# A change to a kernel

A Trainium2 kernel in Tile. Each change is traced through the code before it is run; then its result is given, and at the end why.

## The inputs

From the reference program:

~~~python
kernel_name = 'mk_conv_attn_hybrid_d2_conv_nchw384_2a8d00'
~~~

The reference program's inputs, by name, type and shape:

~~~text
x: float32 [8, 384, 32, 32]
L0_conv_qkv_w: float32 [384, 1152]
L0_conv_qkv_b: float32 [1152]
L0_conv_proj_w: float32 [384, 384]
L0_conv_proj_b: float32 [384]
L0_conv_mlp_w1: float32 [2, 192]
L0_conv_mlp_b1: float32 [192]
L0_conv_mlp_w2: float32 [192, 8]
L0_conv_mlp_b2: float32 [8]
L1_attn_qkv_w: float32 [1152, 384]
L1_attn_proj_w: float32 [384, 384]
L1_attn_proj_b: float32 [384]
L1_ffn_W1: float32 [1536, 384]
L1_ffn_b1: float32 [1536]
L1_ffn_W2: float32 [384, 1536]
L1_ffn_b2: float32 [384]
~~~

## The kernel

This version passes the check below. Parts that the changes do not touch are left out, as marked.

~~~python
from contextlib import ExitStack
import concourse.bass as bass
import concourse.tile as tile
from concourse import bass_isa, mybir
from concourse._compat import with_exitstack
from concourse.bass import ts
from concourse.masks import make_identity
F32 = mybir.dt.float32
F32R = mybir.dt.float32r
AF = mybir.ActivationFunctionType
ALU = mybir.AluOpType
AX = mybir.AxisListType
PSUM = bass.MemoryType.PSUM
DRAM = bass.MemoryType.DRAM
P = 128
QP = P // 2
B, C, IH, IW = 8, 384, 32, 32
N = IH * IW
KC = C // P
MT = N // P
HALF = 512
NH = N // HALF
H0, D0 = 8, 48
S0 = 64
# ... lines 25 to 43 left out
CUT = 4096.0
MASK = -4096
INT = mybir.dt.int32
class _Later:
    def __init__(self):
        self.due = []
    def after(self, steps, work):
        self.due.append([steps, work])
    def step(self):
        for d in self.due:
            d[0] -= 1
        ready = [d for d in self.due if d[0] <= 0]
        self.due = [d for d in self.due if d[0] > 0]
        for d in ready:
            d[1]()
# ... lines 59 to 62 left out
    held = []
# ... lines 64 to 69 left out
BLOCKS = [(pair, s) for pair in range(KC) for s in range(2)]
BLOCKS1 = [(0, 1), (0, 0), (1, 1), (2, 1), (1, 0), (2, 0)]
def _masked(nc, out, of):
    nc.vector.tensor_single_scalar(out.bitcast(INT), of.bitcast(INT), MASK, op=ALU.bitwise_and)
def _mixed(nc, out, low, high):
    nc.vector.scalar_tensor_tensor(out, low, -CUT, high, ALU.mult, ALU.add)
def _cut_weights(nc, k, w, tile, there):
    parts = {}
# ... lines 78 to 82 left out
    def high():
        parts[0] = tile("ch")
        _masked(nc, parts[0], w)
        store(0)
    def low():
        parts[1] = tile("cl")
        nc.vector.tensor_sub(parts[1], w, parts[0])
    def mixed():
        parts[2] = tile("cd")
        _mixed(nc, parts[2], parts[1], parts[0])
        store(2)
# ... lines 94 to 97 left out
class _Cut:
# ... lines 99 to 101 left out
        self.slots = [
            t[:, at : at + size] for t in tiles for at in range(0, t.shape[1] - size + 1, size)
        ]
    def load(self, n):
        pair, s = self.blocks[n]
        self.nc.sync.dma_start(
            self.slots[n % len(self.slots)].bitcast(F32),
            self.there[s * KC + pair].rearrange("p i k c -> p (i k c)"),
        )
    def products(self, n, i, out, part):
        w = self.slots[n % len(self.slots)].rearrange("p (i k c) -> p i k c", i=3, k=KC)
        for k in range(KC):
            for h in range(NH):
                self.nc.tensor.matmul(
                    out[:, h], w[:, i, k], part[k][:, ts(h, HALF)],
                    start=(k == 0 and i != 1), stop=(k == KC - 1 and i != 0),
                )
class _Shared:
    def __init__(self, tc, ctx):
        nc = tc.nc
        self.pool = ctx.enter_context(tc.tile_pool(name="s_pool", bufs=1))
        self.ps = ctx.enter_context(tc.tile_pool(name="s_ps", bufs=4, space=PSUM))
# ... lines 124 to 127 left out
    def mm2(self, name):
        return self.ps.tile([P, NH, HALF], F32, tag="p", name=name)
# ... lines 130 to 133 left out
class _Weights:
    def __init__(self, tc, ins, ready, there, shared):
        self.nc, self.ins, self.ready, self.shared = tc.nc, ins, ready, shared
        self.there = there
    def load(self, here, mean):
        self.w = here.rearrange("p (k c) -> p k c", k=KC)
        self.mean = mean
        self.nc.scalar.dma_start(
            self.w, self.ins["L1_attn_qkv_wT"].rearrange("(k p) c -> p k c", p=P)
        )
    def add(self):
        for k in range(1, KC):
            self.nc.gpsimd.tensor_add(self.mean, self.w[:, 0] if k == 1 else self.mean, self.w[:, k])
    def means(self):
        self.sums = []
        for at in range(0, 3 * C, 2 * HALF):
            pm = self.shared.mm2(f"cm{at}")
            n = min(2 * HALF, 3 * C - at)
            for h in range(-(-n // HALF)):
                w = min(HALF, n - h * HALF)
                cols = slice(at + h * HALF, at + h * HALF + w)
                self.nc.tensor.matmul(
                    pm[:, h, :w], self.shared.ones, self.mean[:, cols], start=True, stop=True
                )
            self.sums.append((at, n, pm.rearrange("p h q -> p (h q)")))
    def take(self):
        for at, n, pm in self.sums:
            self.nc.vector.tensor_scalar_mul(self.mean[:, at : at + n], pm[:, :n], 1.0 / C)
    def subtract(self, k):
        self.nc.gpsimd.tensor_sub(self.w[:, k], self.w[:, k], self.mean)
    def heads(self, k):
        nc = self.nc
        w = self.w[:, k, 0 : 2 * C].rearrange("p (h d) -> p h d", d=D1)
        hm = self.shared.pool.tile([P, 2 * H1], F32, tag="hm", name=f"hm{k}")
        nc.vector.tensor_reduce(hm, w, AX.X, ALU.add)
        nc.gpsimd.tensor_scalar(hm, hm, 1.0 / D1, 1.0, ALU.mult, ALU.mult)
# ... lines 170 to 173 left out
        at = k * 3 * C
# ... lines 175 to 177 left out
class _Start:
    def __init__(self, tc, ready, x1, shared):
        self.nc, self.ready, self.x1, self.shared = tc.nc, ready, x1, shared
    def load_weights(self):
        w = self.shared.weights("wqkv")
        self.nc.sync.dma_start(w, self.ready)
        self.wqkv = w.rearrange("p (k c) -> p k c", k=KC)
    def load_image(self):
        self.image = self.shared.image("bx0")
        self.nc.sync.dma_start(self.image, self.x1[0].rearrange("(k p) n -> p k n", p=P))
def _layer0(tc, ins, x1, sums, shared, weights, beside):
# ... lines 189 to 191 left out
    kept = keep.enter_context(tc.tile_pool(name="a_kept", bufs=1, side="right"))
    with ExitStack() as ctx:
        const = ctx.enter_context(tc.tile_pool(name="a_const", bufs=1))
        qkp = ctx.enter_context(tc.tile_pool(name="a_qk", bufs=NP0))
        ep = ctx.enter_context(tc.tile_pool(name="a_e", bufs=9))
        small = ctx.enter_context(tc.tile_pool(name="a_small", bufs=2))
        dram = keep.enter_context(tc.tile_pool(name="a_dram", bufs=2, space=DRAM))
        mm2 = shared.mm2
        rsqrt = shared.rsqrt
        def etile(name, shape=(P, N), dtype=F32):
            return ep.tile(list(shape), dtype, tag="e", name=name)
        def flat2(t):
            return t.rearrange("p h q -> p (h q)")
        later = _Later()
        over = kept.tile([P, 1], F32, tag="over", name="over")
        nc.gpsimd.memset(over, -1.0)
        SP = S0 - D0
        v = const.tile([P, MT, H0, S0], F32, tag="v", name="v")
# ... lines 210 to 214 left out
        rel = etile("rel")
        w1 = const.tile([P, HID], F32, tag="w1", name="w1")
        b1 = const.tile([HC, 2], F32, tag="b1", name="b1")
        w2 = const.tile([HC, 2, QT], F32, tag="w2", name="w2")
        b2 = const.tile([P, 1], F32, tag="b2", name="b2")
# ... lines 220 to 234 left out
        table = dram.tile([H0, NREL], F32, tag="table", name="table", bufs=1)
        def load(b):
            t = shared.image(f"xn{b}")
            for k in range(KC):
                nc.sync.dma_start(t[:, k], x[b, ts(k, P)].rearrange("p h w -> p (h w)"))
            return t
        first = load(0)
        grow = const.tile([P, H0, GW, IW], F32, tag="grow", name="grow")
        assert FR == S0 - D0
        whole = shared.weights("w0")
        plain, spare = whole[:, 0 : KC * 2 * C], whole[:, KC * 2 * C : KC * 2 * C + 2 * C]
        wqk = plain.rearrange("p (k s h d) -> p k s h d", k=KC, s=2, d=S0)
        wv = const.tile([P, KC, C], F32, tag="wv", name="wv")
        bq = const.tile([P, NF0], F32, tag="bq", name="bq")
        bqk = const.tile([P, 2, NF0], F32, tag="bqk", name="bqk")
        bv = const.tile([P, C], F32, tag="bv", name="bv")
# ... lines 251 to 264 left out
        def place_weights_qk():
            whole = 2 * NF0 * D0
            for s in range(2):
                nc.vector.tensor_copy(
                    wqk[:, :, s, :, 0:D0],
                    raw[:, :, s, 0:whole].rearrange("p k (h d) -> p k h d", d=D0),
                )
                for j in range(2):
                    at = whole + j * D0
                    nc.vector.tensor_copy(
                        wqk[:, :, s, j::2, D0:S0],
                        raw[:, :, s, at : at + D0].rearrange("p k (c d) -> p k c d", d=FR),
                    )
        def load_bias_qk():
            with nc.allow_non_contiguous_dma(reason="a bias, once"):
                for j in range(2):
                    for row, n, at, step in (
                        (j * S0, D0, j * D0, 2 * D0),
                        (j * S0 + D0, FR, (2 * NF0 + j) * D0, FR),
                    ):
                        for s in range(2):
                            nc.sync.dma_start(
                                bqk[row : row + n, s],
                                bass.AP(
                                    qkv_b.tensor, qkv_b.offset + s * C + at, [[1, n], [step, NF0]]
                                ),
                            )
        def load_weights_v_out():
            nc.sync.dma_start(wv, qkv_w[:, 2 * C : 3 * C].rearrange("(k p) c -> p k c", p=P))
            nc.sync.dma_start(bv, qkv_b[2 * C : 3 * C].partition_broadcast(P))
            pw = ins["L0_conv_proj_w"]
            for j in range(2):
                last = (2 * NF0 + j) * D0
                for row, n, at, step in (
                    (j * S0 + SP, D0, j * D0, 2 * D0),
                    (j * S0, FR, last, FR),
                ):
                    nc.sync.dma_start(
                        wp[row : row + n],
                        bass.AP(
                            pw.tensor, pw.offset + at * C, [[C, n], [step * C, NF0], [1, C]]
                        ),
                    )
                nc.sync.dma_start(wl[j * S0 + SP : (j + 1) * S0], pw[last : last + D0])
# ... lines 309 to 312 left out
        def hidden(r):
            hids = {}
            for k in range(2):
                for a in range(2):
                    ph = mm2(f"ph{r}{k}{a}")
# ... lines 318 to 323 left out
                    hid = etile(f"hid{r}{k}{a}", (HC, 2, HALF))
# ... lines 325 to 330 left out
        tiny = const.tile([P, 2], F32, tag="tiny", name="tiny")
        nc.gpsimd.memset(tiny, 0.0)
        def table_part(r, hids):
            pb = mm2(f"pb{r}")
# ... lines 335 to 340 left out
            part = etile(f"part{r}", (P, HALF))
            nc.vector.tensor_scalar_add(backwards(part[:, HALF - 1 : HALF], HALF), pb[:, 0], b2)
            for g in range(P // QT):
                at = g * QN + r * HALF
                n = min(HALF, NREL - at)
                nc.sync.dma_start(
                    table[:, NREL - at - n : NREL - at],
                    part[g * QT : g * QT + H0, HALF - n : HALF],
                )
        def grow_load(h, c, staged):
            run = (WR - 1) * RW + IW
            wide = oT[:, staged, 0 : WR * RW] if staged else etile(f"wide{h}_{c}", (P, WR * RW))
# ... lines 353 to 359 left out
        def grow_turn(h, c, wide):
            last = (WR - 1) * RW + IW - 1
            turned = backwards(wide[:, last : last + 1], (RW, WR), IW)
            if c % 2 == 0:
                nc.scalar.copy(grow[:, h, ts(c, WR), :], turned)
            else:
                nc.vector.tensor_copy(grow[:, h, ts(c, WR), :], turned)
        def group_norm(b, xn):
            stats = small.tile([P, KC, NH, 6], F32, tag="gst", name=f"gst{b}")
            there = dram.tile([C, NH * 6], F32, tag="there", name=f"there{b}")
            back = dram.tile([C, 2], F32, tag="back", name=f"back{b}")
# ... lines 371 to 374 left out
            def measure(k):
                for h in range(NH):
                    nc.vector.bn_stats(stats[:, k, h, :], xn[:, k, ts(h, HALF)])
# ... lines 378 to 387 left out
            def scatter():
                nc.vector.bn_aggr(mv, gs)
                nc.gpsimd.tensor_scalar(mv[:, 1:2], mv[:, 1:2], 1e-5, 0.0, ALU.add, ALU.add)
                nc.gpsimd.tensor_tensor(mv[:, 1:2], mv[:, 1:2], rsqrt[:GROUPS], ALU.pow)
                nc.gpsimd.tensor_scalar(
                    mv[:, 0:1], mv[:, 0:1], mv[:, 1:2], -1.0, ALU.mult, ALU.mult
# ... lines 394 to 401 left out
            def apply(k):
                if b == 0:
                    nc.vector.tensor_scalar(
                        xn[:, k, :], xn[:, k, :], sc[:, k, 1:2], sc[:, k, 0:1], ALU.mult, ALU.add
                    )
                elif b > 1:
                    nc.gpsimd.tensor_scalar(
                        xn[:, k, :], xn[:, k, :], sc[:, k, 1:2], sc[:, k, 0:1], ALU.mult, ALU.add
                    )
                else:
                    nc.scalar.activation(
                        xn[:, k, :], xn[:, k, :], AF.Identity, scale=sc[:, k, 1:2],
# ... lines 414 to 419 left out
        def project_qk(b, xn):
            qk = {
                pair: qkp.tile([P, 2, N], F32, tag="qk", name=f"qk{b}_{pair}") for pair in range(NP0)
            }
            for pair in range(NF0):
                t = qk[pair]
                for s in range(2):
                    pq = mm2(f"pq{b}_{pair}_{s}")
                    for k in range(KC):
                        for h in range(NH):
                            nc.tensor.matmul(
                                pq[:, h],
                                wqk[:, k, s, 2 * pair : 2 * pair + 2, :].rearrange(
                                    "p h d -> p (h d)"
                                ),
                                xn[:, k, ts(h, HALF)],
                                start=(k == 0), stop=(k == KC - 1),
                            )
                    bias = bqk[:, s, pair : pair + 1]
                    if s == 0:
                        nc.vector.tensor_scalar(
                            t[:, s], flat2(pq), bias, D0**-0.5, ALU.add, ALU.mult
                        )
                    else:
                        nc.scalar.activation(t[:, s], flat2(pq), AF.Identity, bias=bias)
                    later.step()
                for j in range(2):
                    nc.sync.dma_start(
                        qk[NF0][j * S0 + pair * FR : j * S0 + (pair + 1) * FR],
                        t[j * S0 + D0 : (j + 1) * S0],
                    )
# ... lines 451 to 462 stand in the diff
                return self.qk[pair]
            def high(self, k):
# ... lines 465 to 476 stand in the diff
                self.parts[1].append(t)
            def mixed(self, k):
# ... lines 479 to 491 stand in the diff
                    bias=bq[:, pair : pair + 1] if s == 0 else bqk[:, s, pair : pair + 1],
                )
                nc.vector.scalar_tensor_tensor(
                    t, flat2(ps[0]), by * (1.0 + 1.0 / CUT), t, ALU.mult, ALU.add
                )
                last = self.tile(NF0)
                for j in range(2):
                    nc.sync.dma_start(
                        last[j * S0 + pair * FR : j * S0 + (pair + 1) * FR, s],
# ... lines 501 to 508 stand in the diff
                        nc.tensor.matmul(
                            pv[:, i, 0:C], xn[:, k, ts(2 * m2 + i, P)], wv[:, k, :],
                            start=(k == 0), stop=(k == KC - 1),
                        )
                for i in range(2):
                    nc.vector.tensor_add(
                        v[:, 2 * m2 + i, :, SP:S0],
                        pv[:, i, 0:C].rearrange("p (h d) -> p h d", d=D0),
                        bv.rearrange("p (h d) -> p h d", d=D0),
                    )
                later.step()
        acc = {}
        def scores(b, qk, u, weigh):
            pair, h, m2 = u
            s = [mm2(f"s{b}_{pair}_{h}_{m2}_{j}") for j in range(2)]
            for i in range(2):
                for c in range(2):
                    for j in range(2):
                        rows = slice(j * S0, j * S0 + D0)
                        nc.tensor.matmul(
                            s[j][ts(c, QP), i], qk[pair][rows, 1, ts(4 * m2 + 2 * i + c, QP)],
                            qk[pair][rows, 0, ts(h, HALF)], start=True, stop=True,
                        )
            finish = weigh()
            w0 = GW - IH - QROWS * 2 * m2 + h * IH // NH
            es = []
            for j in range(2):
                e = etile(f"e{b}_{pair}_{h}_{m2}_{j}")
                near = grow[:, 2 * pair + j, w0, 0:1]
                nc.vector.tensor_add(
# ... lines 539 to 542 left out
                es.append(e)
# ... lines 544 to 546 left out
        def weigh(b, u, es):
            pair, h, m2 = u
            if m2 == 0:
                acc[b, pair] = mm2(f"o{b}_{pair}_{h}")
            po = acc[b, pair]
            for i in range(2):
                for r in range(2):
                    keys = ts(r, QP)
                    for j in range(2):
                        nc.tensor.matmul(
                            po[ts(j, S0), r], v[keys, 2 * m2 + i, 2 * pair + j, :],
                            es[j][keys, ts(i, HALF)], start=(m2 == 0 and i == 0),
                            stop=(m2 == MT // 2 - 1 and i == 1),
                        )
            if m2 < MT // 2 - 1:
                return None
            o = oT[:, pair, ts(h, HALF)]
            nc.scalar.copy(o, po[:, 0])
# ... lines 565 to 569 left out
        def divide(b, pair):
            o = oT[:, pair]
            sd = dram.tile([2, N], F32, tag="sd", name=f"sd{b}_{pair}")
            rd = dram.tile([2, N], F32, tag="rd", name=f"rd{b}_{pair}")
            mine = sums[:, b, pair]
            inv = kept.tile([P, 2 * N // P], F32, tag="inv", name=f"inv{b}_{pair}", bufs=2)
            for j in range(2):
                nc.sync.dma_start(sd[j : j + 1], oT[j * S0 : j * S0 + 1, pair])
# ... lines 578 to 583 left out
            later.after(2, keep_inverse)
            rb = []
            def spread():
                rb.append(kept.tile([P, N], F32, tag="rb", name=f"rb{b}_{pair}"))
                for j in range(2):
                    nc.sync.dma_start(rb[0][ts(j, S0)], rd[j].partition_broadcast(S0))
                later.after(2, multiply)
            def multiply():
                nc.gpsimd.tensor_mul(o, o, rb[0])
                if b == B - 1:
                    if pair < NF0:
                        for j in range(2):
                            nc.gpsimd.memset(oT[j * S0 : j * S0 + SP, pair], 0.0)
                elif pair == NF0:
                    for c in range(NF0):
                        for j in range(2):
                            row = j * S0 + SP + c * FR
                            nc.sync.dma_start(
                                oT[j * S0 : j * S0 + SP, c], oT[row : row + FR, pair]
                            )
            later.after(2 if pair == NF0 else 3, spread)
        pps = {}
        def products(b, m, pairs):
            if (b, m) not in pps:
                pps[b, m] = mm2(f"pp{b}_{m}")
            for k in pairs:
                for h in range(NH):
                    nc.tensor.matmul(
                        pps[b, m][:, h], (wp[:, k] if k < NF0 else wl)[:, ts(m, P)],
                        oT[:, k, ts(h, HALF)],
                        start=(k == 0), stop=(k == (NF0 if b == B - 1 else NF0 - 1)),
                    )
        def residuals(b, temp):
            res = []
            for m in range(KC):
                res.append(temp(f"res{b}_{m}"))
                nc.sync.dma_start(res[m], x[b, ts(m, P)].rearrange("p h w -> p (h w)"))
            return res
        def project_out(b, res, pairs):
            for m in range(KC):
                products(b, m, pairs)
                nc.vector.scalar_tensor_tensor(
                    res[m], flat2(pps[b, m]), bp[:, m : m + 1], res[m], ALU.add, ALU.add
                )
                nc.sync.dma_start(x1[b][ts(m, P), :], res[m])
        units = [
            (pair, h, m2) for pair in range(NP0) for h in range(NH) for m2 in range(MT // 2)
        ]
        stages = group_norm(0, first)
# ... lines 633 to 642 left out
        later.after(1, lambda: table_part(1, hids[1]))
        nc.scalar.activation(tiny[:, 1:2], tiny[:, 0:1], AF.Exp)
        weights.load(*early)
        for at, work in (
            (2, weights.add), (4, weights.means), (5, weights.take), *(
                (at + k, lambda k=k, work=work: work(k))
                for at, work in ((5, weights.subtract), (7, weights.heads)) for k in range(KC)
            ), (10, weights.store),
        ):
            later.after(at, work)
        parts = [(h, c) for h in range(H0) for c in range(4)]
        waiting = []
        def grow_loads(n, staged=None):
            for _ in range(n):
                part = parts.pop(0)
                waiting.append((*part, grow_load(*part, staged)))
        def grow_turns(n):
            for _ in range(n):
                grow_turn(*waiting.pop(0))
        for i, n in enumerate((3, 3, 3, 2, 2, 1, 1, 1)):
            later.after(i + 4, lambda n=n: grow_turns(n))
            later.after(i + 2, lambda n=n: grow_loads(n))
        for i in range(len(parts) // 2):
            later.after(i + (13 if i < 9 else 12), lambda: grow_turns(1))
            at = 1 + i % NF0 if i < 12 else 2 + i % 2
            later.after(i + 10, lambda at=at: grow_loads(1, at))
        qk = project_qk(0, first)
        project_v(0, first)
        nc.gpsimd.tensor_scalar(bq, bqk[:, 0], D0**-0.5, 1.0, ALU.mult, ALU.mult)
        for k in range(KC):
            stages = _cut_weights(
                nc, k, plain[:, ts(k, 2 * C)],
                lambda name, k=k: (
                    spare if name == "ch" else plain[:, ts(k, 2 * C)] if name == "cl"
                    else cut_tile(f"{name}0{k}")
                ),
                cut,
# ... lines 680 to 685 stand in the diff
                done = held.pop(0) if len(held) == LAG else None
                held.append(
                    (u, scores(b, qk, u, lambda: weigh(b, *done) if done else None))
                )
                if i == (12 if b == 0 else 1) and b + 1 < B:
                    xn = load(b + 1)
                    for at, stage in zip(
                        (5, 6, 7, 10, 13, *((14, 15) if b == 0 else (13, 13))),
                        group_norm(b + 1, xn),
                    ):
                        later.after(at, stage)
                if i == 3 and b > 0:
                    project_out(b - 1, residuals(b - 1, etile), range(NF0))
                if b == B - 1:
                    for at, work in beside:
                        if at == i:
                            work()
                later.step()
                if i == 28 and b == 0:
                    cuts = _Cut(
                        nc, cut, BLOCKS,
                        shared.pool.tile([P, KC * 3 * C], F32R, tag="w", name="wc"),
                    )
                    for n in range(BB):
                        cuts.load(n)
                if b in (1, 2, 3) and i == 12:
                    t = cut_tile(f"cw{b}")
                    weights.load_part(b - 1, t)
                    for at, stage in enumerate(
                        weights.cut(
                            b - 1, t, lambda name, b=b, t=t: t if name == "cl" else cut_tile(f"{name}1{b}")
# ... lines 717 to 726 stand in the diff
                    finish()
            if b + 1 == B:
                while held:
# ... lines 730 to 754 stand in the diff
        later.finish()
    def load_rest(temp):
        rest.extend(residuals(B - 1, temp))
    def finish():
        project_out(B - 1, rest, range(NF0, NP0))
        keep.close()
    rest = []
    return load_rest, finish
def _range_check(tc, sums, flag, temp):
    nc = tc.nc
    every = sums.rearrange("p b n c -> p (b n c)")
    good, bad = [], []
    def over():
        good.append(temp("good"))
        nc.vector.tensor_scalar(good[0], every, 1e-20, None, ALU.is_ge)
    def under():
        nc.vector.tensor_scalar(every, every, 1e30, None, ALU.is_le)
    def worst():
        nc.vector.tensor_scalar(good[0], good[0], -1.0, 1.0, ALU.mult, ALU.add)
        bad.extend((temp("bad"), temp("worst")))
        nc.vector.tensor_reduce(bad[0][:, 0:1], good[0], AX.X, ALU.max)
        nc.gpsimd.partition_all_reduce(
            bad[1][:, 0:1], bad[0][:, 0:1], P, bass_isa.ReduceOp.max
        )
    return [
        over, under, lambda: nc.vector.tensor_mul(good[0], good[0], every), worst,
        lambda: nc.vector.tensor_copy(flag, bad[1][:, 0:1]),
    ]
def _layer0_shifted(tc, ins, x1):
    nc = tc.nc
    x = ins["x"]
    with ExitStack() as ctx:
        const = ctx.enter_context(tc.tile_pool(name="g_const", bufs=1))
        ident = const.tile([P, P], F32, tag="ident", name="ident")
        make_identity(nc, ident)
        gn_eps = const.tile([P, 1], F32, tag="gn_eps", name="gn_eps")
        nc.vector.memset(gn_eps, 1e-5)
        gmat = const.tile([P, KC, C], F32, tag="gmat", name="gmat")
        nc.sync.dma_start(gmat, ins["gmat"].rearrange("(k p) c -> p k c", p=P))
        wqk = const.tile([P, KC, 2, H0, S0], F32, tag="wqk", name="wqk")
        wv = const.tile([P, KC, C], F32, tag="wv", name="wv")
        bqk = const.tile([P, 2, NP0], F32, tag="bqk", name="bqk")
        bv = const.tile([P, C], F32, tag="bv", name="bv")
        wp = const.tile([P, NP0, C], F32, tag="wp", name="wp")
        bp = const.tile([P, KC], F32, tag="bp", name="bp")
# ... lines 800 to 803 left out
        for k in range(KC):
            for s in range(2):
                nc.sync.dma_start(
                    wqk[:, k, s, :, 0:D0],
                    qkv_w[ts(k, P), ts(s, C)].rearrange("p (h d) -> p h d", d=D0),
                )
        nc.sync.dma_start(wv, qkv_w[:, 2 * C : 3 * C].rearrange("(k p) c -> p k c", p=P))
        nc.sync.dma_start(bv, qkv_b[2 * C : 3 * C].partition_broadcast(P))
        for h in range(H0):
            rows = slice((h % 2) * S0, (h % 2) * S0 + D0)
            for s in range(2):
                at = s * C + h * D0
                nc.sync.dma_start(bqk[rows, s, h // 2 : h // 2 + 1], qkv_b[at : at + D0].unsqueeze(1))
            nc.sync.dma_start(wp[rows, h // 2, :], ins["L0_conv_proj_w"][ts(h, D0), :])
        with nc.allow_non_contiguous_dma(reason="a bias, once"):
            nc.sync.dma_start(bp, ins["L0_conv_proj_b"].rearrange("(k p) -> p k", p=P))
        grow = const.tile([P, H0, GW, IW], F32, tag="grow", name="grow")
        _relative_bias(tc, ins, grow)
        xp = ctx.enter_context(tc.tile_pool(name="g_x", bufs=1))
        one = ctx.enter_context(tc.tile_pool(name="g_one", bufs=1))
        two = ctx.enter_context(tc.tile_pool(name="g_two", bufs=2))
        sp = ctx.enter_context(tc.tile_pool(name="g_s", bufs=4))
        small = ctx.enter_context(tc.tile_pool(name="g_small", bufs=4))
        ps_s = ctx.enter_context(tc.tile_pool(name="g_ps_s", bufs=2, space=PSUM))
        ps_t = ctx.enter_context(tc.tile_pool(name="g_ps_t", bufs=2, space=PSUM))
        ps_m = ctx.enter_context(tc.tile_pool(name="g_ps_m", bufs=2, space=PSUM))
        v = one.tile([P, MT, H0, S0], F32, tag="v", name="v")
# ... lines 831 to 833 left out
        def load(b):
            t = xp.tile([P, KC, N], F32, tag="x", name="x")
            nc.sync.dma_start(t, x[bass.ds(b, 1)].rearrange("o (k p) h w -> p (o k) (h w)", p=P))
            return t
        def group_norm(b, xt, xn):
# ... lines 839 to 844 left out
            pm = mm(f"gm")
            for m in range(KC):
                for k in range(KC):
                    nc.tensor.matmul(
                        pm[:, m : m + 1], gmat[:, k, ts(m, P)], mv[:, k, 0:1],
# ... lines 850 to 852 left out
            nc.vector.tensor_copy(gmean, pm[:, 0:KC])
# ... lines 854 to 867 left out
            for k in range(KC):
                nc.vector.tensor_scalar(
                    xn[:, k, :], xt[:, k, :], gmean[:, k : k + 1], rstd[:, k : k + 1],
                    ALU.subtract, ALU.mult,
                )
        def project_v(b, xn):
            for mt in range(MT):
                pv = mm(f"pv{mt}")
                for k in range(KC):
                    nc.tensor.matmul(
                        pv[:, 0:C], xn[:, k, ts(mt, P)], wv[:, k, :],
                        start=(k == 0), stop=(k == KC - 1),
                    )
                nc.vector.tensor_add(
                    v[:, mt, :, 0:D0],
                    pv[:, 0:C].rearrange("p (h d) -> p h d", d=D0),
                    bv.rearrange("p (h d) -> p h d", d=D0),
                )
        def project_qk(b, pair, xn):
            qk = two.tile([P, 2, N], F32, tag="qk", name=f"qk{pair}")
            for s in range(2):
                for h in range(NH):
                    pq = mm(f"pq{pair}_{s}_{h}")
                    for k in range(KC):
                        nc.tensor.matmul(
                            pq,
                            wqk[:, k, s, 2 * pair : 2 * pair + 2, :].rearrange("p h d -> p (h d)"),
                            xn[:, k, ts(h, HALF)],
# ... lines 896 to 898 left out
                    if s == 0:
                        nc.vector.tensor_scalar(
                            qk[:, s, ts(h, HALF)], pq, bias, D0**-0.5, ALU.add, ALU.mult
# ... lines 902 to 905 left out
        def batch(b, xt):
            xn = one.tile([P, KC, N], F32, tag="xn", name=f"xn")
            group_norm(b, xt, xn)
            project_v(b, xn)
            oT = one.tile([P, NP0, N], F32, tag="oT", name=f"oT")
            qks, pts = {}, {}
            def scores(u):
                pair, q2, j, i = u
                if pair not in qks:
                    qks[pair] = project_qk(b, pair, xn)
# ... lines 916 to 918 left out
                rows = slice(j * S0, j * S0 + D0)
# ... lines 920 to 928 left out
                nc.vector.tensor_tensor_reduce(
                    out=e, in0=s, in1=grow[:, h, w0 : w0 + IH, :].rearrange("p w c -> p (w c)"),
                    scale=1.0, scalar=-3.4e38, op0=ALU.add, op1=ALU.max, accum_out=mx,
# ... lines 932 to 938 left out
                nc.gpsimd.tensor_scalar(e, e, rden, 1.0, ALU.mult, ALU.mult)
                return e
            def weigh(u, e):
                pair, q2, j, i = u
                h = 2 * pair + j
                if i == 0:
                    pts[pair, q2, j] = two.tile(
                        [P, MT, 2, P], F32, tag="pt", name=f"pt{h}_{q2}"
                    )
                pt = pts[pair, q2, j]
                for g in range(2):
# ... lines 950 to 952 left out
                    if g == 0:
                        nc.scalar.copy(pt[:, 0:4, i, :], tp)
# ... lines 955 to 958 left out
                rows = slice(j * S0, (j + 1) * S0)
                po = mm(f"po{h}_{q2}")
                for m in range(MT):
                    nc.tensor.matmul(
                        po[rows, 0 : 2 * P], v[:, m, h, :], pt[:, m].rearrange("p i q -> p (i q)"),
                        start=(m == 0), stop=(m == MT - 1),
                    )
                nc.scalar.copy(oT[rows, pair, ts(q2, 2 * P)], po[rows, 0 : 2 * P])
            units = [
                (pair, q2, j, i)
                for pair in range(NP0) for q2 in range(MT // 2) for j in range(2) for i in range(2)
            ]
            _pipeline(units, scores, weigh)
            for h in range(NH):
                for m in range(KC):
# ... lines 974 to 980 left out
                    nc.vector.scalar_tensor_tensor(xs, pp, bp[:, m : m + 1], xs, ALU.add, ALU.add)
            nc.sync.dma_start(x1[bass.ds(b, 1)].rearrange("o (k p) n -> p (o k) n", p=P), xt)
        with tc.For_i(0, B, 1) as b:
            batch(b, load(b))
def _relative_bias(tc, ins, grow):
    nc = tc.nc
    with ExitStack() as ctx:
        once = ctx.enter_context(tc.tile_pool(name="r_once", bufs=1))
        pool = ctx.enter_context(tc.tile_pool(name="r_pool", bufs=2))
        psum = ctx.enter_context(tc.tile_pool(name="r_psum", bufs=2, space=PSUM))
        dram = ctx.enter_context(tc.tile_pool(name="r_dram", bufs=1, space=DRAM))
# ... lines 992 to 1003 left out
        for at in range(0, NREL, HALF):
# ... lines 1005 to 1018 left out
        flat = dram.tile([H0, NREL], F32, tag="flat", name="flat")
# ... lines 1020 to 1033 left out
def _layer1(tc, ins, x1, out, shared, start, there, before=None, check=None):
    nc = tc.nc
    with ExitStack() as ctx:
        def pool(name, bufs):
            return ctx.enter_context(tc.tile_pool(name=name, bufs=bufs, reuse_waits="tile"))
        const = pool("b_const", 1)
# ... lines 1040 to 1043 left out
        dram = ctx.enter_context(tc.tile_pool(name="b_dram", bufs=2, space=DRAM))
        later = _Later()
        mm2 = shared.mm2
        rsqrt, ones = shared.rsqrt, shared.ones
        def wtile(name, shape=(P, N), dtype=F32):
            return work.tile(list(shape), dtype, tag="w", name=name)
        def flat2(t):
            return t.rearrange("p h q -> p (h q)")
        def load(b):
            if b % 2 == 0:
                t = shared.image(f"bx{b}")
            else:
                t = xp.tile([P, KC, N], F32, tag="x", name=f"bx{b}")
            nc.sync.dma_start(t, x1[b].rearrange("(k p) n -> p k n", p=P))
            return t
        def chunked(name, cols):
            t = const.tile([P, ins[name].shape[0] // P, cols], F32, tag=name, name=name)
            nc.sync.dma_start(t, ins[name].rearrange("(k p) c -> p k c", p=P))
            return t
        def per_partition(name):
            n = ins[name].shape[0] // P
            t = const.tile([P, n], F32, tag=name, name=name)
# ... lines 1066 to 1070 left out
        wqkv, first = start.wqkv, start.image
# ... lines 1072 to 1099 left out
        wv = const.tile([P, KC, C], F32, tag="wv", name="wv")
# ... lines 1101 to 1103 left out
        more_cut = const.tile([P, 3 * KC * P], F32R, tag="wx", name="wx")
# ... lines 1105 to 1110 left out
        def fold(name, xt):
            xs, sqs, one = [], [], []
            def first():
                sqs.append(square(name, xt, 0))
                xs.append(wtile("tx" + name))
                nc.vector.tensor_add(xs[0], xt[:, 0], xt[:, 1])
# ... lines 1117 to 1138 left out
            d = dram.tile([4, HALF], F32, tag="ts", name="td" + name)
# ... lines 1140 to 1154 left out
        def project_qk(b, pair, s, xt, dst, sq, step=True, middle=None):
            pq = mm2(f"pq{b}_{pair}_{s}")
            order = [(k, h) for k in range(KC) for h in range(NH)]
# ... lines 1158 to 1164 left out
            def take():
                t = qkp.tile([P, N], F32, tag="qk", name=f"qk{b}_{pair}_{s}")
                if s == 0:
                    nc.vector.tensor_copy(t, flat2(pq))
                else:
                    nc.vector.tensor_copy(
                        t.rearrange("c (m p) -> c p m", m=MT),
                        flat2(pq).rearrange("c (p m) -> c p m", m=MT),
                    )
                dst[pair, s] = t
                q = wtile(f"qsq{b}_{pair}_{s}")
                nc.scalar.activation(q, flat2(pq), AF.Square)
                sq[pair, s] = q
# ... lines 1178 to 1207 left out
        def project_cut(b, n, parts, dst, sq, step=True, middle=None, order=(2, 0, 1)):
            pair, s = BLOCKS1[n]
            name = f"{b}_{pair}_{s}"
            ps = mm2("pg" + name), mm2("pm" + name)
# ... lines 1212 to 1217 left out
            def take():
                t = qkp.tile([P, N], F32, tag="qk", name="qk" + name)
                to = t if s == 0 else t.rearrange("c (m p) -> c p m", m=MT)
                of = flat2(ps[0])
                if s == 1:
                    of = of.rearrange("c (p m) -> c p m", m=MT)
                with_ = q if s == 0 else q.rearrange("c (p m) -> c p m", m=MT)
                nc.vector.scalar_tensor_tensor(to, of, 1.0 + 1.0 / CUT, with_, ALU.mult, ALU.add)
                dst[pair, s] = t
                nc.scalar.activation(with_, to, AF.Square)
                sq[pair, s] = q
# ... lines 1229 to 1274 left out
        def project_v(b, xt, m2, c=None, copy=nc.vector.tensor_copy):
            pv = mm2(f"pv{b}_{m2}")
            for i in range(2):
                for k in range(KC):
                    nc.tensor.matmul(
                        pv[:, i, 0:C],
                        xt[:, k].rearrange("c (p m) -> c m p", m=MT)[:, 2 * m2 + i],
                        wv[:, k], start=(k == 0), stop=(k == KC - 1),
                    )
            if c is None:
                copy(v[:, 2 * m2 : 2 * m2 + 2], pv[:, :, 0:C])
            else:
                for i in range(2):
                    m = 2 * m2 + i
                    nc.vector.tensor_scalar_mul(v[:, m], pv[:, i, 0:C], c[:, 1, m : m + 1])
            later.step()
# ... lines 1291 to 1293 left out
        def sign_weights(name, weights, chunks, size):
# ... lines 1295 to 1297 left out
            def load():
                for g in range(NG):
                    raw.append(wtile(f"raw{name}{g}", (P, chunks, size)))
                    nc.sync.dma_start(
                        raw[g], ins[name].rearrange("(k p) c -> p k c", p=P)[:, :, ts(g, size)]
                    )
            def total(g):
                nc.vector.tensor_reduce(mine[:, g : g + 1], raw[g], AX.XY, ALU.add)
            def means():
                pm = mm2(f"gm{name}")
# ... lines 1308 to 1318 left out
        def scores(b, qk, kc, u, weigh):
            pair, h, m2 = u
# ... lines 1321 to 1361 left out
        def weigh(b, oT, u, es):
            pair, h, m2 = u
# ... lines 1364 to 1469 left out
        def layer_norm(b, xt, c):
            high = wide.tile([P, KC, N], F32R, tag="o", name=f"un{b}")
# ... lines 1472 to 1520 left out
        def feed_forward_1(b, un, between):
            y1, py = [], {}
            parts = small.tile([P, FC], F32, tag="parts1", name=f"parts1_{b}")
            def products(m, k):
                if k == 0:
                    py[m] = mm2(f"y1p{b}_{m}")
                for i in range(2):
                    for h in range(NH):
                        nc.tensor.matmul(
                            py[m][:, h], w1[:, k, ts(m, P)], un[k][i][:, ts(h, HALF)],
                            start=(k == 0 and i == 0), stop=(k == KC - 1 and i == 1),
                        )
# ... lines 1533 to 1545 left out
        class Supply:
# ... lines 1547 to 1552 left out
            def split(self, k):
# ... lines 1554 to 1556 left out
                high = work.tile([P, N], F32R, tag="w", name=f"hy{self.b}_{k}")
# ... lines 1558 to 1563 left out
        def feed_forward_2(b, supply, between, xt):
            py = [mm2(f"y2p{b}_{m}") for m in range(KC)]
            def products(k, m):
                for i in range(2):
                    for h in range(NH):
                        nc.tensor.matmul(
                            py[m][:, h], w2[:, k, ts(m, P)], supply.parts[k][i][:, ts(h, HALF)],
                            start=(k == 0 and i == 0), stop=(k == FC - 1 and i == 1),
                        )
# ... lines 1573 to 1589 left out
            def add(k):
# ... lines 1591 to 1599 left out
        def head_rows(b):
            return dram.tile([NP1, 8, HALF], F32, tag="hs", name=f"hd{b}")
# ... lines 1602 to 1640 left out
        for name, weights, shape, at, totals, means, signs in (
            ("L1_ffn_W1T", lambda: w1, (KC, FF // NG), 2, (5, 5, 5, 6, 6), 8, (9, 9, 9, 10, 10)),
            ("L1_ffn_W2T", lambda: w2, (FC, C // NG), 7, (10, 11, 12, 13, 14), 16, (17, 18, 19, 22, 23)),
        ):
# ... lines 1645 to 1654 left out
        for b in range(B):
# ... lines 1656 to 1662 left out
            for i, u in enumerate(units):
# ... lines 1664 to 1670 left out
                if i == 3:
# ... lines 1672 to 1675 left out
                    ahead = load(b + 1) if more else None
# ... lines 1677 to 1680 left out
                    if more and b > 0:
                        if cuts is None:
                            cuts = _Cut(
                                nc, there, BLOCKS1,
                                shared.pool.tile([P, KC * 3 * C], F32R, tag="w", name="wc1"),
# ... lines 1686 to 1716 left out
            else:
                nqk, sq, d, nkc = {}, {}, head_rows(b + 1), kc_tile(b + 1)
                def project(n, step=True, middle=None, order=(2, 0, 1)):
                    if b == 0:
                        return project_qk(b + 1, *BLOCKS[n], ahead, nqk, sq, step, middle)
                    return project_cut(b + 1, n, parts, nqk, sq, step, middle, order)
# ... lines 1723 to 1757 left out
                if b == 0:
                    project(1)
                    take = project(2, step=False)
# ... lines 1761 to 1764 left out
                    take = project(3, step=False)
# ... lines 1766 to 1823 left out
def tile_conv_attn_hybrid(ctx: ExitStack, tc: tile.TileContext, ins, out):
    dram = ctx.enter_context(tc.tile_pool(name="x1", bufs=1, space=DRAM))
# ... lines 1826 to 1831 left out
    with ExitStack() as main, tc.manual_schedule():
        shared = _Shared(tc, main)
        start = _Start(tc, ready, x1, shared)
        before = _layer0(
            tc, ins, x1, sums, shared, _Weights(tc, ins, ready, there, shared),
            [(5, start.load_weights), (6, start.load_image)],
        )
# ... lines 1839 to 1843 left out
    with tc.If(out_of_range > 0):
        _layer0_shifted(tc, ins, x1)
        with ExitStack() as again, tc.manual_schedule():
            shared = _Shared(tc, again)
# ... lines 1848 to 1884 left out
~~~

## The check

Each version is built for the chip and then run in the instruction-level simulator with its race detector on. The run must end, and the outputs must be finite and agree with the reference within bounds. A version can fail by a data race, a semaphore race, a deadlock, NaN or inf, wrong values, a read of memory that it has not written, or a refusal by the build. The simulator fills memory that was never written with NaN and refuses most reads of bytes that still belong to an earlier tile. Tile gives a tile its slot at its first write; tiles of one tag take their slots in the order in which the code first writes them, while other ready work may be reordered; a deadlock over slots is found when the kernel is built.

## Change 1, to the kernel above

~~~diff
--- before.py
+++ after.py
@@ -451,12 +451,29 @@
             return qk
         BB = len(BLOCKS) // 2
         cut = dram.tile([len(BLOCKS), P, 3, KC, P], F32, tag="cut", name="cut", bufs=1)
+        cut_v = dram.tile([P, 3, KC, C], F32, tag="cutv", name="cutv", bufs=1)
         def cut_tile(name):
             return etile(name)[:, 0 : 2 * C]
+        def cut_weights_v(k):
+            w = wv[:, k]
+            t = etile(f"cv{k}")
+            high, mixed = t[:, 0:C], t[:, HALF : HALF + C]
+            def first():
+                _masked(nc, high, w)
+                nc.sync.dma_start(cut_v[:, 0, k], high)
+                nc.vector.tensor_sub(w, w, high)
+            def second():
+                _mixed(nc, mixed, w, high)
+                nc.sync.dma_start(cut_v[:, 2, k], mixed)
+                nc.vector.tensor_scalar_mul(w, w, CUT)
+                nc.sync.dma_start(cut_v[:, 1, k], w)
+            first()
+            later.after(2, second)
         class Ahead:
             def __init__(self, b, xn):
                 self.b, self.xn = b, xn
                 self.qk = {}
+                self.parts, self.ps = [[], [], []], {}
             def tile(self, pair):
                 if pair not in self.qk:
                     self.qk[pair] = qkp.tile([P, 2, N], F32, tag="qk", name=f"qk{self.b}_{pair}")
@@ -465,12 +482,10 @@
                 return self.tile(k // 2)[:, k % 2]
             def mask(self, k):
                 _masked(nc, self.high(k), self.xn[:, k])
-            def highs(self):
-                self.parts = [[], [], []]
-                for k in range(KC):
-                    t = etile(f"xh{self.b}_{k}", dtype=F32R)
-                    nc.scalar.copy(t, self.high(k))
-                    self.parts[0].append(t)
+            def round(self, k):
+                t = etile(f"xh{self.b}_{k}", dtype=F32R)
+                nc.scalar.copy(t, self.high(k))
+                self.parts[0].append(t)
             def low(self, k):
                 t = etile(f"xl{self.b}_{k}", dtype=F32R)
                 nc.vector.tensor_sub(t, self.xn[:, k], self.high(k))
@@ -479,13 +494,15 @@
                 t = etile(f"xd{self.b}_{k}", dtype=F32R)
                 _mixed(nc, t, self.parts[1][k].bitcast(F32), self.high(k))
                 self.parts[2].append(t)
-            def project(self, cuts, n, order):
+            def products(self, cuts, n, i):
+                if (n, i // 2) not in self.ps:
+                    pair, s = BLOCKS[n]
+                    self.ps[n, i // 2] = mm2(f"p{'gm'[i // 2]}{self.b}_{pair}_{s}")
+                cuts.products(n, i, self.ps[n, i // 2], self.parts[i])
+            def take(self, n):
                 pair, s = BLOCKS[n]
                 t = self.tile(pair)[:, s]
-                name = f"{self.b}_{pair}_{s}"
-                ps = mm2("pg" + name), mm2("pm" + name)
-                for i in order:
-                    cuts.products(n, i, ps[i // 2], self.parts[i])
+                ps = self.ps.pop((n, 0)), self.ps.pop((n, 1))
                 by = D0**-0.5 if s == 0 else 1.0
                 nc.scalar.activation(
                     t, flat2(ps[1]), AF.Identity, scale=-by / CUT,
@@ -501,8 +518,37 @@
                         t[j * S0 + D0 : (j + 1) * S0],
                     )
                 later.step()
-        def project_v(b, xn, some=range(MT // 2)):
-            for m2 in some:
+            def load_weights_v(self, wh):
+                t = shared.pool.tile([P, KC, N], F32R, tag="x", name=f"wx{self.b}")
+                t = t.rearrange("p k n -> p (k n)")[:, 0 : 2 * KC * C]
+                nc.sync.dma_start(
+                    t.bitcast(F32), cut_v[:, 1:3].rearrange("p i k c -> p (i k c)")
+                )
+                t = t.rearrange("p (i k c) -> p i k c", i=2, k=KC)
+                self.wv = wh, t[:, 0], t[:, 1]
+            def project_v(self, m2):
+                ps = [mm2(f"v{g}{self.b}_{m2}") for g in "gm"]
+                for i in range(2):
+                    for part in (2, 0, 1):
+                        for k in range(KC):
+                            nc.tensor.matmul(
+                                ps[part // 2][:, i, 0:C],
+                                self.parts[part][k][:, ts(2 * m2 + i, P)], self.wv[part][:, k],
+                                start=(k == 0 and part != 1), stop=(k == KC - 1 and part != 0),
+                            )
+                for i in range(2):
+                    to = v[:, 2 * m2 + i, :, SP:S0]
+                    pg, pm = (p[:, i, 0:C].rearrange("p (h d) -> p h d", d=D0) for p in ps)
+                    nc.vector.scalar_tensor_tensor(
+                        to, pm, -1.0 / CUT, bv.rearrange("p (h d) -> p h d", d=D0),
+                        ALU.mult, ALU.add,
+                    )
+                    nc.vector.scalar_tensor_tensor(
+                        to, pg, 1.0 + 1.0 / CUT, to, ALU.mult, ALU.add
+                    )
+                later.step()
+        def project_v(b, xn):
+            for m2 in range(MT // 2):
                 pv = mm2(f"pv{b}_{m2}")
                 for i in range(2):
                     for k in range(KC):
@@ -680,6 +726,8 @@
             )
             for at, stage in zip(((9, 11, 13, 15), (20, 21, 22, 23), (24, 25, 26, 27))[k], stages):
                 later.after(at + 1, stage)
+        for k in range(KC):
+            later.after(30 + 2 * k, lambda k=k: cut_weights_v(k))
         for b in range(B):
             held = []
             for i, u in enumerate(units):
@@ -717,10 +765,14 @@
                         )
                     ):
                         later.after(4 + at, stage)
-                if b + 1 < B and i in (28, 29, 31):
-                    if i == 28:
+                masks, rounds = ((28, 29, 31), ()) if b == 0 else ((25, 26, 27), (28, 29, 30))
+                if b + 1 < B:
+                    if i == masks[0]:
                         ahead = Ahead(b + 1, xn)
-                    ahead.mask((28, 29, 31).index(i))
+                    if i in masks:
+                        ahead.mask(masks.index(i))
+                    if i in rounds:
+                        ahead.round(rounds.index(i))
             def weigh_held():
                 finish = weigh(b, *held.pop(0))
                 if finish is not None:
@@ -730,25 +782,37 @@
                     weigh_held()
                 break
             order = [n % len(BLOCKS) for n in range(b % 2 * BB, b % 2 * BB + len(BLOCKS))]
-            def project(some):
-                for n in some:
-                    ahead.project(cuts, n, (0, 1, 2) if n == order[0] else (2, 0, 1))
-                    if n in order[:BB]:
-                        cuts.load((n + BB) % len(BLOCKS))
-            ahead.highs()
+            if b == 0:
+                wh = const.tile([P, KC, C], F32R, tag="wv", name="wvh")
+                nc.sync.dma_start(wh.bitcast(F32), cut_v[:, 0])
+                for k in range(KC):
+                    ahead.round(k)
             for k in range(2):
                 ahead.low(k)
-            project_v(b + 1, xn, [0])
             weigh_held()
             ahead.low(2)
+            ahead.load_weights_v(wh)
             weigh_held()
-            ahead.mixed(0)
-            project_v(b + 1, xn, [1])
-            for k in range(1, KC):
+            for k in range(KC):
                 ahead.mixed(k)
-            project(order[:BB])
-            project_v(b + 1, xn, [2, 3])
-            project(order[BB:])
+            def load_behind(n):
+                if n in order[:BB]:
+                    cuts.load((n + BB) % len(BLOCKS))
+            for n in order[:2]:
+                for i in range(2):
+                    ahead.products(cuts, n, i)
+            for n in order[:2]:
+                ahead.products(cuts, n, 2)
+                ahead.take(n)
+                load_behind(n)
+            for at, n in enumerate(order[2:], 2):
+                for i in (2, 0, 1):
+                    ahead.products(cuts, n, i)
+                ahead.take(n)
+                load_behind(n)
+                if at == BB - 1:
+                    for m2 in range(MT // 2):
+                        ahead.project_v(m2)
             qk = ahead.qk
         for m in range(KC):
             products(B - 1, m, range(NF0))
~~~

### Trace

1. The hunks in diff order.
 - Hunk 1: new DRAM tile `cut_v` [P,3,KC,C], and `cut_weights_v(k)`, which takes an "e" tile, splits `wv[:, k]` in place and stores three parts on `nc.sync`. `Ahead` gains `self.parts, self.ps`.
 - Hunk 2: `highs` becomes `round(k)`, with "e" tiles of F32R.
 - Hunk 3: `project` splits into `products(cuts, n, i)` and `take(n)`, with PSUM tag "p".
 - Hunk 4: `load_weights_v` takes a shared tag "x" tile and reads `cut_v[:, 1:3]`. The new `project_v(m2)` takes two PSUM tiles and writes `v`. The old `project_v` loses `some`.
 - Hunk 5: `later.after(30 + 2 * k, lambda k=k: cut_weights_v(k))`.
 - Hunk 6: mask and round units change: (28,29,31) for b 0, otherwise (25,26,27) and (28,29,30).
 - Hunk 7: at the batch end, `wh` is allocated in `const` under tag "wv" and loaded from `cut_v[:, 0]`; the product order changes.

2. Operands of `cut_weights_v`. `t` is [P,1024]; `high` is columns 0..383 and `mixed` is 512..895, so they are disjoint. All are fp32 in SBUF on the Vector engine, starting at partition 0. `mixed` = -4096*low + high is formed before `w` is scaled by `CUT`, so part 1 holds 4096*low. The arithmetic is coherent, and the operands are legal.

3. PSUM in `products`/`take`. `self.ps` is keyed (n, i//2): parts 0 and 1 share key 0, and part 2 has key 1. For `order[:2]`, i = 0,1 opens two "pg" tiles; then i = 2 opens "pm" for the first n, giving three live tiles. `take` pops both, and the second n opens its "pm". Each tile is [P,2,512] fp32, which is 4 KiB or two banks, so four buffers fill 16 KiB. At most three or four are live. In `cuts.products`, start is (k==0 and i != 1) and stop is (k==2 and i != 0): part 0 opens, part 1 closes, and part 2 does both. The group is well formed.

4. PSUM in the new `project_v`. Column block i uses `ps[...][:, i, 0:C]`, one bank per i. Part order 2, 0, 1 gives "m" its own group, and "g" starts at part 0 and stops at part 1. By the Trainium skill on PSUM, a `first_mm` clears only the bank that holds its output, so i = 0 and i = 1 do not disturb one another. Each Vector instruction takes one PSUM input, `pm` or `pg`, and the other is in SBUF, so the rule of one PSUM input holds.

5. The timing of the split of `wv`. Does `cut_weights_v` finish before `wh` is loaded? `_Later.step` subtracts 1 from every entry and runs those at 0 or below. The registration stands after `qk = project_qk(0, first)` and `project_v(0, first)`, so their `later.step()` calls do not count towards it. The unit loop follows, with one printed `later.step()` per unit.

6. The number of units. `units` runs over NP0 pairs, NH = 1024/512 = 2 and MT//2 = 4. Eight heads in pairs give NP0 = 4; NF0 = 48/16 = 3 regular pairs plus the pair at index NF0 agree with that. So 4*2*4 = 32 units, and `held` lives across i = 0..31. Batch 0 therefore gives steps 1 to 32, step s at i = s-1.

7. The delays by hand. Work appended while a step runs is first decremented at the next step, so `later.after(2, second)` runs two steps on.
 - k=0: `first` at step 30 (i = 29), `second` at step 32 (i = 31).
 - k=1: `first` at step 32 (i = 31), `second` at step 34.
 - k=2: `first` at step 34, `second` at step 36.
 Steps 34 and 36 do not occur inside the loop of batch 0.
 As a cross-check, the last `_cut_weights` stage is at 27+1 = 28, i = 27, just before `if i == 28 and b == 0` loads from `cut`. That spacing agrees with one step per unit.

8. Which step comes after the loop? `weigh_held` contains no printed step; `low`, `round`, `mixed` and `load_weights_v` contain none. The next `later.step()` ends `take`: `order[0]` gives step 33, `order[1]` step 34, `order[2]` step 35. The new `project_v(0)` then ends with step 36.

9. What is traced before step 33? `wh = const.tile([P, KC, C], F32R, tag="wv", name="wvh")` and `nc.sync.dma_start(wh.bitcast(F32), cut_v[:, 0])`. The old tile is `const.tile([P, KC, C], F32, tag="wv", name="wv")` in a pool with `bufs=1`. Both share the single slot, so the first write of `wh` must wait until every accessor of `wv` has finished.

10. The remaining accessors of `wv`. At step 34, `second` for k=1 reads and scales `wv[:, 1]`, then stores it, and `first` for k=2 masks and subtracts `wv[:, 2]`. At step 36, `second` for k=2 reads, scales and stores `wv[:, 2]`. All of these are written in the code after the load of `wh`.

11. Can those accessors run while the load of `wh` is held? `second` stores with `nc.sync.dma_start(cut_v[:, 1, k], w)` on the same sync queue, behind the held load. The slot needs that store, and the store stands behind the load: a cycle. There is another on the Vector engine. `second` for k=2 stands behind the `scalar_tensor_tensor` of `ahead.project_v(0)`, which reads PSUM filled by matmuls with `self.wv[0]` = `wh`. Those wait for the load of `wh`. The section is under `tc.manual_schedule()`, so the written order is what is laid out.

12. Would the data be right without the slot? The load reads `cut_v[:, 0]` for all k, but `cut_v[:, 0, 2]` is first stored at step 34. `load_weights_v` reads `cut_v[:, 1:3]` while only k=0 has both parts stored. So DRAM bytes never written would be read too. That fault would need a run; the slot wait is met when the kernel is built.

13. Other places. The shared tag "x" tile for `wx` is wanted after the image `xn`; its pool `s_pool` has `bufs=1`, and whether that wait can be met stays undecided. The earlier rounding for b > 0 takes three "e" tiles while scores continue, with 9 buffers; this is possible pressure, and is not needed for the verdict.

14. Weighing. The cycle on tag "wv" follows from counted steps (32 available, 36 needed) and one slot, and it holds in the written order. The reads of unwritten `cut_v` are equally real but come later. The forecast is a slot deadlock found by the build, with the unwritten read as the lesser alternative.

Verdict before the run: it deadlocks (chance of passing: 4 in 100).

### Result

The version deadlocked.

~~~text
DeadlockException: Deadlock detected!
Tile wvh_1441 (needed by I-1442, InstDMACopy from kernel.py::787) is waiting for a slot of tag 'wv' of pool 'a_const' (bufs=1); all of that tag's slots are held by wv_127.
Tile xd1_2_1486 (needed by I-1487, InstTensorScalarPtr from kernel.py::75) is waiting for a slot of tag 'e' of pool 'a_e' (bufs=9); all of that tag's slots are held by cv1_1431, xd1_0_1482, xd1_1_1484, xh1_0_1443, xh1_1_1445, xh1_2_1447, xl1_0_1449, xl1_1_1451, xl1_2_1461.
If the tiles on a line above must be live at the same time, raise bufs= for their tag or give some of them another tag.
  line 1945, in kernel: with _tile.TileContext(nc) as tc:
~~~

## Trying a fix

Steps 7 to 11 found it: `wvh_1441` waits for `wv_127`, whose last uses are written behind its load. `cv1_1431` among the nine "e" holders is the chunk begun at step 32, so `xd1_2_1486` starves too. The delay 30 in `later.after` must shrink.

~~~diff
--- before.py
+++ after.py
@@ -728,5 +728,5 @@
                 later.after(at + 1, stage)
         for k in range(KC):
-            later.after(30 + 2 * k, lambda k=k: cut_weights_v(k))
+            later.after(24 + 2 * k, lambda k=k: cut_weights_v(k))
         for b in range(B):
             held = []
~~~

The chunks now begin at steps 24, 26 and 28 and end at 26, 28 and 30, inside batch 0's 32 steps, so every use of `wv` and store to `cut_v` precedes the loads. In the loop, four score tiles, two "cv" and likely one "cd" fit nine "e" slots; afterwards three each of `xh`, `xl` and `xd` fill them exactly. The wait of `wx` for the one shared "x" slot remains a risk. Chance of passing: 86 in 100.

The patched version passed the check.

The run confirms that every use of `wv` and every store to `cut_v` now comes before the load of `wh`; it was not run on a chip. The patch cures the fault and gives up no part of the change. The forecast's loop count rests partly on left-out lines. "must shrink" is too strong: calling `cut_weights_v` directly, at points early enough inside batch 0's loop, would also place the accesses earlier.

## Why change 1 failed

The rule that decides the case is that a slot held by a tile with later accessors cannot be given away, and `bufs=1` on `const` leaves no other slot. Before the change `wv` was the only printed tile of its tag in that pool, so no printed tile of that tag waited for its slot, and late uses of it held up no such tile.

On a chip. The build stops while the instructions are being ordered, so no program exists and nothing reaches a chip.

The trace in hindsight. Steps 6 to 11 decided it and hold: 32 steps available, 36 needed, one slot. Step 13 looked at the `e` tag only for b > 0; the message shows that tag also full in the handover after batch 0. The second fault, step 12's read of `cut_v` before its parts are stored, never ran by itself; in the patched version all those stores are written by step 30. Step 13 left the wait for the "x" slot undecided; the patched version keeps that code and passes.

To carry over. When a change needs a slot of a full tag for a new tile and defers work on a tile that holds one by step counts, count the steps that really occur before the new tile's first write, and include delays that deferred work adds itself.
